# A change to a kernel

A Trainium2 kernel in raw Bass for eight cores. Each change is traced through the code before it is run; then its result is given, and at the end why.

## The inputs

From the reference program:

~~~python
kernel_name = 'mk_audio_tower_d2_tok_audfeat512_r4_4fab04'
~~~

The reference program's inputs, by name, type and shape, before any split over the cores:

~~~text
x: float32 [4, 750, 128]
L0_tok_W_z: float32 [128, 128, 2]
L0_tok_b_z: float32 [128]
L0_tok_W_f: float32 [128, 128, 2]
L0_tok_b_f: float32 [128]
L0_tok_W_o: float32 [128, 128, 2]
L0_tok_b_o: float32 [128]
L0_attn_Wqk: float32 [128, 256]
L0_attn_bqk: float32 [256]
L0_attn_Wv: float32 [128, 128]
L0_attn_bv: float32 [128]
L0_attn_Wo: float32 [128, 128]
L0_attn_bo: float32 [128]
L0_attn_rotations: float32 [8, 4, 16]
L0_ffn_router_w: float32 [128, 4]
L0_ffn_router_b: float32 [4]
L0_ffn_enc_w1: float32 [4, 128, 256]
L0_ffn_enc_b1: float32 [4, 256]
L0_ffn_enc_w2: float32 [4, 256, 256]
L0_ffn_enc_b2: float32 [4, 256]
L0_ffn_enc_g: float32 [4, 256]
L0_ffn_enc_beta: float32 [4, 256]
L0_ffn_attn_in_w: float32 [4, 256, 768]
L0_ffn_attn_in_b: float32 [4, 768]
L0_ffn_attn_out_w: float32 [4, 256, 256]
L0_ffn_attn_out_b: float32 [4, 256]
L0_ffn_lstm_wi_f: float32 [4, 256, 1024]
L0_ffn_lstm_wh_f: float32 [4, 256, 1024]
L0_ffn_lstm_b_f: float32 [4, 1024]
L0_ffn_lstm_wi_b: float32 [4, 256, 1024]
L0_ffn_lstm_wh_b: float32 [4, 256, 1024]
L0_ffn_lstm_b_b: float32 [4, 1024]
L0_ffn_sig_w1: float32 [4, 512, 256]
L0_ffn_sig_b1: float32 [4, 256]
L0_ffn_sig_w2: float32 [4, 256, 256]
L0_ffn_sig_b2: float32 [4, 256]
L0_ffn_tan_w1: float32 [4, 512, 256]
L0_ffn_tan_b1: float32 [4, 256]
L0_ffn_tan_w2: float32 [4, 256, 256]
L0_ffn_tan_b2: float32 [4, 256]
L0_ffn_dec_w1: float32 [4, 256, 256]
L0_ffn_dec_b1: float32 [4, 256]
L0_ffn_dec_w2: float32 [4, 256, 128]
L0_ffn_dec_b2: float32 [4, 128]
L0_ffn_dec_g: float32 [4, 128]
L0_ffn_dec_beta: float32 [4, 128]
L1_attn_W_Q: float32 [128, 128]
L1_attn_W_K: float32 [128, 128]
L1_attn_W_V: float32 [128, 128]
L1_ffn_pos_w: float32 [128, 1, 3]
L1_ffn_pos_b: float32 [128]
L1_ffn_qkv_w: float32 [384, 128]
L1_ffn_qkv_b: float32 [384]
L1_ffn_wo_w: float32 [128, 128]
L1_ffn_wo_b: float32 [128]
~~~

## The kernel

This version passes the check below. Parts that the changes do not touch are left out, as marked.

~~~python
from contextlib import ExitStack
import concourse.bass as bass
from concourse import mybir
ALU = mybir.AluOpType
ACT = mybir.ActivationFunctionType
F32 = mybir.dt.float32
F16 = mybir.dt.float16
BF16 = mybir.dt.bfloat16
AX = mybir.AxisListType.X
P = 128
B, T, E = 1, 749, 4
D_EXPERT = 2 * P
BANK = 512
# ... lines 14 to 39 left out
GATE_COLS = 8
# ... lines 41 to 46 left out
def start_from_one(nc, sems):
    for s in sems:
        for each in s if isinstance(s, list) else (s,):
            for one in each if isinstance(each, list) else (each,):
                nc.gpsimd.sem_inc(one, 1)
# ... lines 52 to 55 left out
def stage_tok(nc, x, w_tok, b_tok, h_out):
    with ExitStack() as ctx:
# ... lines 58 to 112 left out
        def _(dve):
            for b in range(B):
                k = b % 2
                dve.wait_ge(gate_out, 3 * b + 3)
                nc.vector.tensor_tensor(fz[:, k], gate[:, k, 1], gate[:, k, 0], ALU.mult).then_inc(step, 1)
# ... lines 118 to 120 left out
                nc.vector.tensor_tensor_scan(cell[:, k], gate[:, k, 1], inp[:, k], 0.0, ALU.mult, ALU.add).then_inc(step, 1)
# ... lines 122 to 124 left out
                nc.vector.tensor_tensor(h_sb[:, k], gate[:, k, 2], cell[:, k], ALU.mult).then_inc(step, 1)
def stage_norm(nc, name, h_in, n_out, o_in=None, sum_in=None, w_o=None, cols=None, h_out=None, conv=False, pick=None,
               n_half=None, h_half=None):
    with ExitStack() as ctx:
# ... lines 129 to 263 left out
        def _(dve):
# ... lines 265 to 271 left out
            def share(b):
# ... lines 273 to 275 left out
                nc.vector.tensor_tensor(o_sb[:, b], o_sb[:, b], sum_sb[:, b], ALU.mult).then_inc(share_step, 1)
# ... lines 277 to 289 left out
            for b in range(N):
# ... lines 291 to 301 left out
                nc.vector.tensor_tensor(n_sb[:, k, 1:width + 1], d_sb[:, k], r_sb[:, k], ALU.mult).then_inc(done, 1)
                if conv:
                    dve.wait_ge(n_done, b + 1)
                    nc.vector.tensor_scalar(y_sb[:, k], n_sb[:, k, 0:width], col_sb[:, 2:3], col_sb[:, 1:2],
                                            ALU.mult, ALU.add).then_inc(conv_step, 1)
                    for tap in (1, 2):
                        dve.wait_ge(conv_step, 3 * b + tap)
                        nc.vector.scalar_tensor_tensor(y_sb[:, k], n_sb[:, k, tap:width + tap], col_sb[:, 2 + tap:3 + tap],
                                                       y_sb[:, k], ALU.mult, ALU.add).then_inc(conv_step, 1)
                    dve.wait_ge(conv_step, 3 * b + 3)
                    nc.vector.tensor_tensor(y_sb[:, k], n_sb[:, k, 1:width + 1], y_sb[:, k], ALU.add).then_inc(ready, 1)
            if pick is not None:
                dve.wait_ge(pick_loaded, 16)
                dve.wait_ge(ready, N)
                for n, whole in enumerate((y_sb[:, 0], h_sb[:, 0])):
                    nc.vector.tensor_scalar(own[:, n], whole[:, 0:TH], pick_sb[:, 0:1], None, ALU.mult).then_inc(own_done, 1)
                    dve.wait_ge(own_done, 2 * n + 1)
                    nc.vector.scalar_tensor_tensor(own[:, n], whole[:, T - TH:T], pick_sb[:, 1:2], own[:, n], ALU.mult, ALU.add
                                                   ).then_inc(own_done, 1)
def stage_qkv(nc, name, src, w_qkv, cols, v_bias, q_parts, k_parts, v_aug, experts, heads, scale, q_src=None, early=None):
# ... lines 322 to 328 left out
    with ExitStack() as ctx:
# ... lines 330 to 444 left out
        def _(dve):
            nc.vector.memset(v_sb[:], 1.0).then_inc(ones_done, 1)
            dve.wait_ge(ones_done, 1)
            for job in range(JOBS):
# ... lines 449 to 455 left out
                for m in range(max(QK, NT)):
                    if m < QK:
                        k = m % 2
                        dve.wait_ge(qk_mm, QK * job + m + 1)
                        nc.vector.tensor_scalar(whole[:, k, 0:width(m)], qk_ps[k][:, 0:width(m)], col_sb[:, e, m:m + 1],
                                                scale if m < MC else 1.0, ALU.add, ALU.mult).then_inc(whole_done, 1)
# ... lines 462 to 474 left out
def stage_encode(nc, n_in, w1, w2, cols, e_out):
    D = D_EXPERT
    with ExitStack() as ctx:
# ... lines 478 to 607 left out
        def _(dve):
            nc.vector.memset(eps_sb[:], EPS)
            nc.vector.memset(avg[:], 1.0 / D).then_inc(const_done, 1)
            for e in range(JOBS):
# ... lines 612 to 619 left out
                for m in range(2):
                    nc.vector.tensor_tensor(x_sb[:, e % 2, m], x_sb[:, e % 2, m], r_sb[:], ALU.mult).then_inc(y_done, 1)
def stage_lstm_inputs(nc, o_in, sum_in, w_o, w_i, cols, xw, wh, w_mv, half_scale, w_inv):
# ... lines 623 to 625 left out
    with ExitStack() as ctx:
# ... lines 627 to 638 left out
        x_sb = sb("x", [P, 2, 2, XW, GATE_COLS])
# ... lines 640 to 654 left out
        peak_done, most_done, scale_step, scaled, hi_done, lo_done = (
            sem(n) for n in ("peak_done", "most_done", "scale_step", "scaled", "hi_done", "lo_done"))
# ... lines 657 to 662 left out
        def parts(n):
            d, e = divmod(n, E)
            pairs = w_mv[:, d, e].rearrange("p k j w x -> p (k j) w x")
            return raw[:, n % RAW].rearrange("p (y x) -> p y x", x=GATE_COLS * 32), pairs[:, :, 0], pairs[:, :, 1]
# ... lines 667 to 743 left out
        def _(pool):
            def load(n):
                if n >= RAW:
                    pool.wait_ge(lo_done, n - RAW + 1)
# ... lines 748 to 758 left out
        def _(act):
            act.wait_ge(twice_done, 1)
            for i in range(trips):
# ... lines 762 to 771 left out
                for e in range(E):
                    for n in range(16):
# ... lines 774 to 778 left out
                        if n == 12 and 2 <= job < N + 2:
                            act.wait_ge(scaled, 3 * (job - 1))
                            whole, high, _ = parts(job - 2)
                            nc.scalar.activation(high, whole, ACT.Copy).then_inc(hi_done, 1)
        @block.vector
        def _(dve):
            dve.wait_ge(cols_loaded, 16 * E)
            nc.vector.tensor_scalar(twice[:].rearrange("p e n -> p (e n)"), col_sb[:].rearrange("p e n -> p (e n)"), 2.0, None, ALU.mult
# ... lines 787 to 790 left out
            def scales(n):
# ... lines 792 to 801 left out
                for half in range(2):
                    nc.vector.tensor_scalar(half_scale[:, d, half * E + e:half * E + e + 1], own, 0.5, None, ALU.mult).then_inc(scale_step, 1)
                dve.wait_ge(scale_step, base + 5)
                gates = raw[:, n % RAW].rearrange("p (x m c) -> p x m c", m=GATE_COLS, c=32)
                for (m0, m1), doubled in (((0, G_GATE), 1.0), ((G_GATE, O_GATE), 2.0), ((O_GATE, GATE_COLS), 1.0)):
                    nc.vector.tensor_scalar(gates[:, :, m0:m1], gates[:, :, m0:m1], inv, doubled, ALU.mult, ALU.mult).then_inc(scaled, 1)
            def low_parts(n):
                src, hi, lo = parts(n)
                dve.wait_ge(hi_done, n + 1)
                dve.wait_ge(scaled, 3 * n + 3)
                nc.vector.tensor_tensor(lo, src, hi, ALU.subtract).then_inc(lo_done, 1)
            for i in range(trips):
                lo, hi = XW_CHUNKS[i]
                wide = hi - lo
                def share(e):
# ... lines 817 to 820 left out
                    nc.vector.tensor_tensor(flat(o_sb), flat(o_sb), flat(sum_sb), ALU.mult).then_inc(share_step, 1)
# ... lines 822 to 830 left out
            dve.wait_ge(lo_done, N)
def stage_decode(nc, hist, spare, w_inv, n_in, h_in, w_s1, w_s2, w_t1, w_t2, w_d1, w_d2, w_r, cols, h_out):
    D = D_EXPERT
    S1, S2, T1, T2, D1, D2, GG, BETA, RB = 0, 2, 4, 6, 8, 10, 11, 12, 13
    with ExitStack() as ctx:
# ... lines 836 to 1058 left out
        def _(dve):
# ... lines 1060 to 1064 left out
            def unscale(e):
                dve.wait_ge(first_loaded[e], 32)
                for w in (s1, t1):
                    for d in range(2):
                        rows = w[:, e, 2 * d:2 * d + 2]
                        nc.vector.tensor_scalar(rows, rows, w_inv[:, d * E + e:d * E + e + 1], None, ALU.mult).then_inc(unscaled, 1)
# ... lines 1071 to 1074 left out
            def tail(i, e):
# ... lines 1076 to 1082 left out
                nc.vector.tensor_tensor(x, x, r_sb[:, 0:wide], ALU.mult).then_inc(fin, 1)
                dve.wait_ge(fin, f + 3)
                nc.vector.tensor_scalar(x, x, col_sb[:, e % E, GG:GG + 1], col_sb[:, e % E, BETA:BETA + 1], ALU.mult, ALU.add
# ... lines 1086 to 1089 left out
                nc.vector.tensor_tensor(dst, x, share[:, 0:wide] if e % E == E - 1 else log[:, e, 0:wide], ALU.mult).then_inc(fin, 1)
# ... lines 1091 to 1100 left out
            def trip(i, first_trip):
# ... lines 1102 to 1132 left out
                for e in range(E):
                    nc.vector.tensor_tensor(log[:, e, 0:wide] if e < E - 1 else share[:, 0:wide], log[:, e, 0:wide], top[:, 1, 0:wide], ALU.mult).then_inc(soft, 1)
                for e in range(E):
# ... lines 1136 to 1138 left out
                    for m in range(2):
                        dve.wait_ge(gate_out, job * 4 + 3 + m + 1)
                        dve.wait_ge(d_mm, job * 2 + 1)
                        nc.vector.tensor_tensor(g_sb[:, m, 0:wide], gate[:, m, 0:wide], gate[:, 2 + m, 0:wide], ALU.mult).then_inc(g_done, 1)
# ... lines 1143 to 1159 left out
def stage_retention(nc, n_in, h_in, w_q, w_k, w_v, decay, h_out):
# ... lines 1161 to 1163 left out
    with ExitStack() as ctx:
# ... lines 1165 to 1250 left out
        def _(dve):
            for b in range(B):
# ... lines 1253 to 1257 left out
                def weighted(c):
# ... lines 1259 to 1263 left out
                    nc.vector.tensor_tensor(sd[0:k1 - k0, c % 2], s_ps[c % 2][0:k1 - k0, 0:T], dec_sb[0:k1 - k0, at:at + T], ALU.mult
                                            ).then_inc(sd_done, 1)
                weighted(0)
                for c in range(NT):
# ... lines 1268 to 1273 left out
                    nc.vector.tensor_tensor(a_sb[0:k1 - k0, c % 2], sd[0:k1 - k0, c % 2], sg[0:k1 - k0, c % 2], ALU.mult
# ... lines 1275 to 1513 left out
def stage_topk_attention(nc, name, q_parts, k_parts, v_aug, o_out, sum_out, ident, units):
    with ExitStack() as ctx:
# ... lines 1516 to 1688 left out
        def _(dve):
            for i in range(pairs):
# ... lines 1691 to 1703 left out
                def minus_maximum(n):
# ... lines 1705 to 1707 left out
                    nc.vector.tensor_scalar(negmax[:, n % 2:n % 2 + 1], best[:, n % 2, 0, 0:1], -1.0, None, ALU.mult
# ... lines 1709 to 1728 left out
                copy_sums(2 * Q_TILES - 1)
def stage_lstm(nc, w_mv, half_scale, xw, hist):
    SLOT = 16
    PARTS_IN = 2
    WIN = 3 * SLOT
    D = 2
    STARTS = [0] + list(range(8, T, LOAD))
    CHUNK_OF = [(lo, min(hi, T)) for lo, hi in zip(STARTS, STARTS[1:] + [T])]
    N_CHUNKS = len(CHUNK_OF)
    GROUPS = (tuple((0, e) for e in range(3)), tuple((1, e) for e in range(3)), ((0, 3), (1, 3)))
    A, B_, C = range(3)
    N = [len(chains) for chains in GROUPS]
    with ExitStack() as ctx:
        sems = []
        ctx.callback(end_stage, nc, sems)
        def sem(n):
            sems.append(nc.alloc_semaphore(f"lstm_{n}"))
            return sems[-1]
        def each_group(n, shape, dt=F32):
            return [ctx.enter_context(nc.sbuf_tensor(f"lstm_{n}{g}", shape(size), dt)) for g, size in enumerate(N)]
        xw_sb = ctx.enter_context(nc.sbuf_tensor("lstm_xw", [P, 2, D, E, LOAD, GATE_COLS], F32))
        h_st = each_group("h_st", lambda n: [P, n * (2 * WIN + 1) + SLOT], F16)
        zt = each_group("zt", lambda n: [P, 2, GATE_COLS, (PARTS_IN + 1) * SLOT])
        z_sb = each_group("z", lambda n: [P, GATE_COLS * n])
        gates = each_group("gates", lambda n: [P, GATE_COLS * n])
        o_sb = each_group("o", lambda n: [P, 2 * n])
        o_scale = each_group("o_scale", lambda n: [P, 2 * n])
        o_scaled = each_group("o_scaled", lambda n: [P, 2 * n])
        prod = each_group("prod", lambda n: [P, 4 * n])
        tc_sb = each_group("tc", lambda n: [P, 2 * n])
        z_ps = [ctx.enter_context(nc.psum_tensor(f"lstm_z_ps{g}", [P, BANK], F32)) for g in range(len(N))]
        zeroed, scale_kept = sem("zeroed"), sem("scale_kept")
        xw_loaded = [[sem(f"xw_loaded{d}_{k}") for k in range(2)] for d in range(D)]
        xw_put, z_ready, turned, z_done, o_turned, zo_done, tanh_done, o_done, prod_done, c_done, h_factors = (
            [sem(f"{n}{g}") for g in range(len(N))]
            for n in ("xw_put", "z_ready", "turned", "z_done", "o_turned", "zo_done", "tanh_done", "o_done", "prod_done",
                      "c_done", "h_factors"))
        hi_done, now_done, lo_done = ([sem(f"{n}{g}") for g in range(len(N))] for n in ("hi_done", "now_done", "lo_done"))
        block = ctx.enter_context(nc.Block())
        def window(c, k):
            return (2 * c + k) * WIN + c
        def lo_then_hi(g, c, k):
            at = window(c, k) - c
            return h_st[g][:, at:at + 2 * SLOT]
        def hi_alone(g, c, k):
            at = window(c, k) - c + SLOT
            return h_st[g][:, at:at + 2 * SLOT]
        def columns(g, part):
            shifted = h_st[g][:, 0:N[g] * (2 * WIN + 1)].rearrange("p (c x) -> p c x", c=N[g])
            return shifted[:, :, 0:2 * WIN].rearrange("p c (k y) -> p k c y", k=2)[:, :, :, part * SLOT]
        by_chain = lambda x, g: x.rearrange("p (k c) -> p k c", c=N[g])
        def time(d, j):
            return j if d == 0 else T - 1 - j
        def factors(g):
            return by_chain(o_scaled[g][:], g), by_chain(tc_sb[g][:], g)
        def chunk(j):
            return next(n for n, (_, b) in enumerate(CHUNK_OF) if j < b)
        def over_chains(g, one):
            first, second = one(*GROUPS[g][0]), one(*GROUPS[g][1])
            rows, inner = first.ap[0], [list(pair) for pair in first.ap[1:]]
            return bass.AP(first.tensor, first.offset, [list(rows)] + inner + [[second.offset - first.offset, N[g]]])
        def now(g, j):
            return over_chains(g, lambda d, e: hist[:, d, :, time(d, j)].rearrange("p (k e) -> p k e", e=E)[:, :, e])
        def term(g, j):
            i = chunk(j)
            a, b = CHUNK_OF[i]
            return over_chains(g, lambda d, e: xw_sb[:, i % 2, d, e, j - a if d == 0 else b - 1 - j])
        @block.sync
        def _(sp):
            for i, (a, b) in enumerate(CHUNK_OF):
                for d in range(D):
                    if i >= 2:
                        sp.wait_ge(xw_put[d], CHUNK_OF[i - 2][1])
                        sp.wait_ge(xw_put[C], CHUNK_OF[i - 2][1])
                    first = a if d == 0 else T - b
                    sp.dma_start(xw_sb[:, i % 2, d, :, 0:b - a], xw[d].rearrange("e p t g -> p e t g")[:, :, first:first + b - a]
                                 ).then_inc(xw_loaded[d][i % 2], 16)
        @block.tensor
        def _(pe):
            pe.wait_ge(zeroed, 2 * len(N))
# ... lines 1809 to 1822 stand in the diff
                                mm = nc.tensor.matmul(z_ps[g][32 * tile:32 * tile + 32, 0:GATE_COLS * 32], lo_then_hi(g, c, k),
                                                      w_mv[:, d, e, k, tile, 0], start=False, stop=(c == N[g] - 1 and k == 1))
                    mm.then_inc(z_ready[g], 1)
        @block.gpsimd
        def _(pool):
            def put(g, j):
                i = chunk(j)
                if j == CHUNK_OF[i][0]:
                    for d in sorted({d for d, _ in GROUPS[g]}):
                        pool.wait_ge(xw_loaded[d][i % 2], 16 * (i // 2 + 1))
                nc.gpsimd.tensor_copy(zt[g][:, j % 2, :, PARTS_IN * SLOT:PARTS_IN * SLOT + N[g]], term(g, j)).then_inc(xw_put[g], 1)
            def out_factor(g, j):
                pool.wait_ge(o_done[g], j + 1)
                nc.gpsimd.tensor_tensor(o_scaled[g][:], o_sb[g][:], o_scale[g][:], ALU.mult).then_inc(h_factors[g], 1)
            def keep(g, j):
                o, tc = factors(g)
                pool.wait_ge(h_factors[g], 2 * j + 2)
# ... lines 1840 to 1846 stand in the diff
                for g in range(len(N)):
                    put(g, j)
            for j in range(T):
                if j:
                    keep(C, j - 1)
                    low(C, j - 1)
                out_factor(A, j)
                if j and j + 1 < T:
                    put(C, j + 1)
                keep(A, j)
                low(A, j)
                if j + 2 < T:
                    put(A, j + 2)
                out_factor(B_, j)
                keep(B_, j)
                low(B_, j)
                if j + 2 < T:
                    put(B_, j + 2)
                out_factor(C, j)
            keep(C, T - 1)
            for g in range(len(N)):
                pool.wait_ge(now_done[g], T)
        @block.scalar
        def _(act):
            def gate_tanh(g, j):
                act.wait_ge(z_done[g], j + 1)
                nc.scalar.activation(gates[g][:, 0:O_GATE * N[g]], z_sb[g][:, 0:O_GATE * N[g]], ACT.Tanh, scale=0.5).then_inc(tanh_done[g], 1)
# ... lines 1874 to 1879 stand in the diff
            for j in range(T):
                if j:
                    cell_tanh(C, j - 1)
                for g in (A, B_):
                    gate_tanh(g, j)
                    out_gate(g, j)
                    cell_tanh(g, j)
                gate_tanh(C, j)
                out_gate(C, j)
            cell_tanh(C, T - 1)
        @block.vector
        def _(dve):
            def turn(g, j, m0, m1):
                return nc.vector.transpose(zt[g][:, j % 2, m0:m1, 0:PARTS_IN * SLOT], z_ps[g][:, m0 * 32:m1 * 32])
            def total(g, j, m0, m1):
                terms = zt[g][:, j % 2, m0:m1].rearrange("p m (x n) -> p m n x", n=SLOT)[:, :, 0:N[g]]
                return nc.vector.tensor_reduce(z_sb[g][:, m0 * N[g]:m1 * N[g]].rearrange("p (m c) -> p m c", c=N[g]), terms, AX, ALU.add)
            def gate_turn(g, j):
                dve.wait_ge(z_ready[g], j + 1)
                turn(g, j, 0, O_GATE).then_inc(turned[g], 1)
            def gate_total(g, j):
                dve.wait_ge(turned[g], j + 1)
                total(g, j, 0, O_GATE).then_inc(z_done[g], 1)
            def out_turn(g, j):
                if j + 1 < T:
                    dve.wait_ge(xw_put[g], j + 2)
                turn(g, j, O_GATE, GATE_COLS).then_inc(o_turned[g], 1)
            def out_total(g, j):
                dve.wait_ge(o_turned[g], j + 1)
                total(g, j, O_GATE, GATE_COLS).then_inc(zo_done[g], 1)
            def products(g, j):
                dve.wait_ge(tanh_done[g], j + 1)
                nc.vector.scalar_tensor_tensor(prod[g][:], gates[g][:, 0:4 * N[g]], 1.0, gates[g][:, 4 * N[g]:8 * N[g]], ALU.add, ALU.mult
                                               ).then_inc(prod_done[g], 1)
            def cell(g, j):
                dve.wait_ge(prod_done[g], j + 1)
                nc.vector.scalar_tensor_tensor(gates[g][:, 6 * N[g]:8 * N[g]], prod[g][:, 2 * N[g]:4 * N[g]], 0.5, prod[g][:, 0:2 * N[g]],
                                               ALU.mult, ALU.add).then_inc(c_done[g], 1)
# ... lines 1918 to 1924 stand in the diff
                for c, (d, e) in enumerate(chains):
                    nc.vector.tensor_scalar(by_chain(o_scale[g][:], g)[:, :, c], half_scale[:, d].rearrange("p (k e) -> p k e", e=E)[:, :, e],
                                            2.0, None, ALU.mult).then_inc(scale_kept, 1)
            dve.wait_ge(scale_kept, 2 * E)
            dve.wait_ge(zeroed, 2 * len(N))
            for g in range(len(N)):
                nc.vector.sem_inc(hi_done[g], 1)
                nc.vector.sem_inc(lo_done[g], 1)
            for g in range(len(N)):
                dve.wait_ge(xw_put[g], 1)
            for j in range(T):
                gate_turn(A, j)
                gate_total(A, j)
                out_turn(A, j)
                if j:
                    high(C, j - 1)
                out_total(A, j)
                products(A, j)
                cell(A, j)
                gate_turn(B_, j)
                high(A, j)
                gate_total(B_, j)
                out_turn(B_, j)
                out_total(B_, j)
                products(B_, j)
                gate_turn(C, j)
                cell(B_, j)
                gate_total(C, j)
                out_turn(C, j)
                high(B_, j)
                products(C, j)
                out_total(C, j)
                cell(C, j)
            high(C, T - 1)
def audio_tower(nc, a, out):
    def scratch(name, shape, dt=F32):
        return nc.dram_tensor(f"scratch_{name}", list(shape), dt, kind="Internal").ap()
    def attention(name, src, w, cols, v_bias, experts, heads, scale, own=None):
        units = experts * B * heads // QUAD
        queries = T if own is None else TH
        q = scratch(f"{name}_q", (units, 3, QUAD * HD, queries), BF16)
        k = scratch(f"{name}_k", (units, 3, QUAD * HD, T), BF16)
        v = scratch(f"{name}_v", (units, T, P))
        o = scratch(f"{name}_o", (units, QUAD * HD, queries))
        sums = scratch(f"{name}_sums", (units, QUAD * HD, queries))
        with ExitStack() as kept:
            early = EarlyUnits(nc, kept, name, q, k, v, units) if own is None else None
            stage_qkv(nc, f"{name}p", src, w, cols, v_bias, q, k, v, experts, heads, scale, own, early)
            if own is not None:
                stage_topk_attention(nc, name, q, k, v, o, sums, a["ident"], units)
            else:
                stage_softmax_attention(nc, name, o, sums, units, early)
        return o, sums
    h0, h1, h2, h3 = (scratch(f"h{n}", (P, B, T)) for n in range(4))
    n0, n1, n2, n3 = (scratch(f"n{n}", (P, B, T)) for n in range(4))
    h_own, n_own = scratch("h_own", (P, TH)), scratch("n_own", (P, TH))
    as_source = lambda n: n.rearrange("(e k p) b t -> e k p b t", e=1, k=1)
    by_batch = lambda pair: [o.rearrange("(b g) r t -> b (g r) t", b=B) for o in pair]
    by_expert = lambda pair: [o.rearrange("(e b g) r t -> e b (g r) t", e=E, b=B) for o in pair]
    stage_tok(nc, a["x"], a["w_tok"], a["b_tok"], h0)
    stage_norm(nc, "norm0", h0, n0)
    o0 = attention("att0", as_source(n0), a["w_qkv0"], a["cols_qkv0"], a["bv0"], 1, 8, 1.0 / 4.0)
    stage_norm(nc, "norm1", h0, n1, *by_batch(o0), a["wo0"], a["cols_o0"], h1)
    enc = scratch("enc", (E, 2, P, B, T))
    stage_encode(nc, n1, a["enc_w1"], a["enc_w2"], a["cols_enc"], enc)
    oe = attention("atte", enc, a["attn_in_w"], a["cols_qkve"], a["bve"], E, 16, 1.0 / 4.0)
    xw = scratch("xw", (2, E, P, T, GATE_COLS))
    recurrent = ExitStack()
    with recurrent:
        keep = lambda name, shape, dt=F32: recurrent.enter_context(nc.sbuf_tensor(f"lstm_{name}", shape, dt))
        w_mv = keep("w_mv", [P, 2, E, 2, 4, 2, GATE_COLS * 32], F16)
        half_scale, w_inv = keep("half_scale", [P, 2, 2 * E]), keep("w_inv", [P, 2 * E])
        stage_lstm_inputs(nc, *by_expert(oe), a["attn_out_w"], (a["wi_f"], a["wi_b"]), a["cols_xw"], xw, a["wh"], w_mv, half_scale, w_inv)
        hist = keep("hist", [P, 2, 2 * E, T])
        stage_lstm(nc, w_mv, half_scale, xw, hist)
        spare = w_mv[:].rearrange("p d e k j w x -> p (d e k j w x)").bitcast(F32)
        stage_decode(nc, hist, spare, w_inv, n1, h1, a["sig_w1"], a["sig_w2"], a["tan_w1"], a["tan_w2"], a["dec_w1"], a["dec_w2"],
                     a["router_w"], a["cols_dec"], h2)
    stage_norm(nc, "norm2", h2, n2)
    stage_retention(nc, n2, h2, a["w_q1"], a["w_k1"], a["w_v1"], a["decay"], h3)
    stage_norm(nc, "norm3", h3, n3, cols=a["cols_o1"], conv=True, pick=a["pick"], n_half=n_own, h_half=h_own)
    o1 = attention("att1", as_source(n3), a["w_qkv1"], a["cols_qkv1"], a["bv1"], 1, 8, float(P) ** -0.5, own=n_own)
    stage_norm(nc, "norm4", h_own.rearrange("p (b t) -> p b t", b=B), None, *by_batch(o1), a["wo1"], a["cols_o1"], out)
def kernel(**inputs):
    import numpy as np
    import concourse.bacc as bacc
    from concourse.bass_utils import run_bass_kernel_spmd as run
    g = {k: np.asarray(v) for k, v in inputs.items()}
    ffn = lambda n: g["L0_ffn_" + n]
    columns = lambda v: v.reshape(-1, P).T
    ecolumns = lambda v: v.reshape(E, -1, P).transpose(0, 2, 1)
    zero = np.zeros((P, 1), np.float32)
    tiles = lambda w: w.reshape(E, 2, P, GATE_COLS, 4, 32).transpose(0, 2, 1, 4, 3, 5).reshape(E, P, -1)
    off = P * (TILES - 1)
    distance = np.abs(np.arange(P)[:, None] - np.arange(off + T)[None] + off)
    decay = (0.96875 ** distance).astype(np.float32)
    taps = ("L0_tok_W_z", "L0_tok_W_f", "L0_tok_W_o")
    arrays = {
        "w_tok": np.stack([g[n].transpose(1, 2, 0) for n in taps], axis=1),
        "b_tok": np.stack([g["L0_tok_b_z"], g["L0_tok_b_f"], g["L0_tok_b_o"]], axis=1),
        "w_qkv0": np.concatenate([g["L0_attn_Wqk"], g["L0_attn_Wv"]], axis=1)[None],
        "cols_qkv0": columns(g["L0_attn_bqk"])[None],
        "bv0": g["L0_attn_bv"][None],
        "wo0": g["L0_attn_Wo"],
        "cols_o0": np.concatenate([columns(g["L0_attn_bo"])] + [zero] * 4, axis=1),
# ... lines 2030 to 2045 left out
        "cols_o1": np.concatenate([columns(g["L1_ffn_wo_b"]), columns(g["L1_ffn_pos_b"]), g["L1_ffn_pos_w"][:, 0]], axis=1),
        "w_qkv1": g["L1_ffn_qkv_w"].T[None],
        "cols_qkv1": columns(g["L1_ffn_qkv_b"][:2 * P])[None],
# ... lines 2049 to 2067 left out
~~~

## The check

Each version is built for the chip and then run in the instruction-level simulator with its race detector on. The run must end, and the outputs must be finite and agree with the reference within bounds. A version can fail by a data race, a semaphore race, a deadlock, NaN or inf, wrong values, a read of memory that it has not written, or a refusal by the build. The simulator fills memory that was never written with NaN and refuses most reads of bytes that still belong to an earlier tile.

## Change 1, to the kernel above

~~~diff
--- before.py
+++ after.py
@@ -1809,14 +1809,12 @@
             with nc.tensor.Fori(0, T):
                 for g, chains in enumerate(GROUPS):
                     pe.wait_ge(hi_done[g], 1)
-                    nc.tensor.sem_inc(hi_done[g], -1)
                     for c, (d, e) in enumerate(chains):
                         for k in range(2):
                             for tile in range(4):
                                 nc.tensor.matmul(z_ps[g][32 * tile:32 * tile + 32, 0:GATE_COLS * 32], hi_alone(g, c, k),
                                                  w_mv[:, d, e, k, tile, 1], start=(c == 0 and k == 0), stop=False)
                     pe.wait_ge(lo_done[g], 1)
-                    nc.tensor.sem_inc(lo_done[g], -1)
                     for c, (d, e) in enumerate(chains):
                         for k in range(2):
                             for tile in range(4):
@@ -1840,7 +1838,6 @@
                 nc.gpsimd.tensor_tensor(now(g, j), o, tc, ALU.mult).then_inc(now_done[g], 1)
             def low(g, j):
                 pool.wait_ge(hi_done[g], 1)
-                nc.gpsimd.sem_inc(hi_done[g], -1)
                 pool.wait_ge(now_done[g], j + 1)
                 nc.gpsimd.tensor_tensor(columns(g, 0), now(g, j), columns(g, 1), ALU.subtract).then_inc(lo_done[g], 1)
             for j in range(2):
@@ -1874,6 +1871,8 @@
             def out_gate(g, j):
                 act.wait_ge(zo_done[g], j + 1)
                 nc.scalar.activation(o_sb[g][:], z_sb[g][:, O_GATE * N[g]:], ACT.Sigmoid).then_inc(o_done[g], 1)
+                nc.scalar.sem_inc(hi_done[g], -1)
+                nc.scalar.sem_inc(lo_done[g], -1)
             def cell_tanh(g, j):
                 act.wait_ge(c_done[g], j + 1)
                 nc.scalar.activation(tc_sb[g][:], gates[g][:, O_GATE * N[g]:], ACT.Tanh, scale=0.5).then_inc(h_factors[g], 1)
@@ -1918,7 +1917,7 @@
             def high(g, j):
                 o, tc = factors(g)
                 dve.wait_ge(h_factors[g], 2 * j + 2)
-                nc.vector.tensor_tensor(columns(g, 1), o, tc, ALU.mult).then_inc(hi_done[g], 2 if j + 1 < T else 1)
+                nc.vector.tensor_tensor(columns(g, 1), o, tc, ALU.mult).then_inc(hi_done[g], 1)
             for g, chains in enumerate(GROUPS):
                 nc.vector.memset(h_st[g][:], 0.0).then_inc(zeroed, 1)
                 nc.vector.memset(gates[g][:], 0.0).then_inc(zeroed, 1)
~~~

### Trace

1. Hunks in order.
 - PE loop: removes `nc.tensor.sem_inc(hi_done[g], -1)` and the same for `lo_done[g]`. The waits `pe.wait_ge(hi_done[g], 1)` and `pe.wait_ge(lo_done[g], 1)` stay, with constant thresholds inside `Fori(0, T)`.
 - Pool `low`: removes its decrement of `hi_done[g]`; its wait stays.
 - ACT `out_gate`: adds a decrement of `hi_done[g]` and of `lo_done[g]` after the Sigmoid.
 - DVE `high`: the increment becomes 1 instead of 2 (it was 1 already for the last j).
 No buffer, bank, shape or index moves.

2. Counts for group A. Start: `nc.vector.sem_inc(hi_done[g], 1)` and the lo twin give hi=1, lo=1. Trip 0: PE waits at 1 and 1, ACT takes both to 0, `high(A,0)` makes hi=1, `low(A,0)` makes lo=1. Each middle trip repeats this. After j=748: 749 decrements, 750 increments, so hi=1 and lo=1 remain. For C, `low(C, T-1)` is absent, so lo ends at 0 and hi at 1. The totals never starve a wait. `end_stage`, which handles leftovers, is not printed; the earlier version already left C's hi and A's lo at 1.

3. Can the decrement come before the waits of the same trip? `out_gate(g,j)` has `act.wait_ge(zo_done[g], j + 1)`. That follows `out_total`, `out_turn`, and `gate_turn`'s `dve.wait_ge(z_ready[g], j + 1)`; z_ready rises on the PE's last matmul, after both PE waits of trip j. The earlier `low(g,j-1)` wait stands on Pool before the `put(g, j + 1)` that `out_turn(g, j)` waits for; for the last j, it stands before an `out_factor` that a `high` ahead of `out_total(g, j)` on DVE waits for. The decrement is ordered after these waits.

4. Can `low(g,j)` pass on an old hi? Before it, `keep(g,j)` waits `h_factors[g] >= 2j+2`, which needs `cell_tanh(g,j)`. On ACT that instruction follows the two decrements, for C too, where it comes in the next trip. So hi has fallen to 0 before `low` waits, and only `high(g,j)` raises it. `high(g,j)` waits on the same count, so its increment also follows the decrement. The sem_inc may run before the Sigmoid completes, but nothing here depends on that.

5. Can the PE's own wait of trip j+1 pass on the old hi? Trip 0: hi and lo of A, B and C are all 1. PE runs A's 24 plus 24 matmuls, then B's 48, then C's 32, with every wait met by the initial values. It then reaches trip 1 with `pe.wait_ge(hi_done[A], 1)`. The token from trip 0 is gone only if ACT has run `out_gate(A,0)`. No PE wait between A at trip 0 and A at trip 1 concerns that: the waits are on hi and lo of B and C, all preset.

6. Does a middle trip add an order? At trip j, PE's C part waits for `high(C,j-1)` and `low(C,j-1)`. On DVE, `high(C, j - 1)` stands before `out_total(A, j)`, and on Pool `low(C, j-1)` stands before `out_factor(A, j)`. Neither waits for A's `zo_done` of trip j. So PE can finish C of trip j with A's decrement still pending. The old `nc.tensor.sem_inc(hi_done[g], -1)` consumed the token on PE's own queue; nothing replaces it.

7. Consequence. The wait of trip j+1 can be met either by the increment before trip j or by `high(A,j)`, and ACT's -1 is unordered with it. If passed early, the `start=True` matmuls would overwrite `z_ps[A]` while `out_turn(A,j)` may still read it, and use h from the previous step. The Trainium skill's PSUM page says a TensorE write against a VectorE read on one bank and quadrant collides. That data race follows from the loose wait.

8. Do timings hide it? PE's C matmuls (16 of them for the low part, 256 columns each) take over a microsecond, and DVE plus ACT need a short chain, so values may well come out right and a hang is not forced. A stale pass on one schedule stays possible, and a race detector judges order, not luck.

9. Weighing: operands and totals are sound, and Pool's and DVE's uses are closed by `h_factors`. The open place is PE's un-consumed wait on hi (and lo) against ACT's decrement. The semaphore race is met first, since trip 1 already shows it; data race on `z_ps` is the second candidate. Forecast: failure as a semaphore race.

Verdict before the run: it fails with a semaphore race (chance of passing: 6 in 100).

### Result

The version failed with a semaphore race.

~~~text
SemaphoreRace: PE (I-10834) waits for semaphore $139 lstm_hi_done0 >= 1 but is not ordered after Activation (I-29081) (decremented it to 0), which can make it false again: on hardware the wait may pass before that, after it, or never.
~~~

## Trying a fix

Steps 5 and 6 found it: PE I-10834 is the wait on `hi_done[A]` (`$139`, `lstm_hi_done0`), and Activation I-29081 is `out_gate`'s decrement to 0. PE must consume both counts itself, `hi_done` only after its `lo_done` wait, which follows Pool's wait. This covers every group.

~~~diff
--- before.py
+++ after.py
@@ -1816,4 +1816,6 @@
                                                  w_mv[:, d, e, k, tile, 1], start=(c == 0 and k == 0), stop=False)
                     pe.wait_ge(lo_done[g], 1)
+                    nc.tensor.sem_inc(hi_done[g], -1)
+                    nc.tensor.sem_inc(lo_done[g], -1)
                     for c, (d, e) in enumerate(chains):
                         for k in range(2):
@@ -1872,6 +1874,4 @@
                 act.wait_ge(zo_done[g], j + 1)
                 nc.scalar.activation(o_sb[g][:], z_sb[g][:, O_GATE * N[g]:], ACT.Sigmoid).then_inc(o_done[g], 1)
-                nc.scalar.sem_inc(hi_done[g], -1)
-                nc.scalar.sem_inc(lo_done[g], -1)
             def cell_tanh(g, j):
                 act.wait_ge(c_done[g], j + 1)
~~~

PE's next wait now follows its own decrement. `low(g, j)` waits for `hi_done` before raising `lo_done`, so PE's next decrement cannot undercut Pool; `h_factors` puts both new increments after the current decrements. The single count from `high` and Pool's missing decrement stay. Groups A and B now end with `hi_done` at 1 where the passing kernel left 0. The left-out `end_stage` likely clears that, since other counts end at hundreds, so the remaining risk is small. Chance of passing: 91 in 100.

The patched version passed the check.

The run confirms that PE's own decrements, with `hi_done` behind the `lo_done` wait, close the race under the check; it was not run on a chip. This cures the fault and keeps the single count and Pool's missing decrement. It gives up ACT as the decrementer. "PE must consume both counts itself" is too strong: a signal from ACT after its decrements, awaited by PE, would also order them. That `end_stage` clears leftovers was a guess.

## Why change 1 failed

The race message states the rule: a wait must not be left unordered against a decrement that can make it false again. Before the change, each PE decrement stood behind its wait in PE's own queue, and in every trip but the last `high` added 2, one count each for PE and Pool, so neither decrement could make the other engine's wait false.

By the code, a chip could be harmed too: an early pass would use old `h_st` and could overwrite `z_ps` before `out_turn` reads it. How often that would happen was not measured.

The trace in hindsight. The forecast of change 1 was right. Steps 5 and 6 decided it, and both hold. Recounted: A has 24 plus 24 matmuls, B 48, C 32; A's hi has 750 increments against 749 decrements. Step 8's "over a microsecond" is a guess: 16 matmuls of 256 columns take about 1.7 µs in series at 2.4 GHz, but the four `tile` outputs are different column tiles, which the Trainium skill's tensor engine page says can overlap. Step 2 set aside the unprinted `end_stage`. Step 7's overwrite of `z_ps` was not reported; the patched version lacks it, since PE's next A wait needs `high(A, j)`, which follows `out_turn` through `o_turned`, `zo_done`, `o_done` and `h_factors`.

To carry over. When the decrement of a reused token semaphore moves or comes to serve several waiters, check every wait that it can make false: each engine's wait for the current token must be ordered before the decrement, and its next wait after it, in the first trip with seeded tokens as well as in the middle; balanced totals do not show this.
